# A change to a kernel

A Trainium2 kernel in raw Bass. Each change is traced through the code before it is run; then its result is given, and at the end why.

## The inputs

From the reference program:

~~~python
kernel_name = 'mk_xattn_ffn_d2_seqx_r4_3a98b7'
~~~

The reference program's inputs, by name, type and shape:

~~~text
x: float32 [4, 512, 512]
ctx_2048: float32 [4, 512, 512]
mask_BxS2_bk0: bool [4, 512]
L0_ffn_gate_w: float32 [1408, 512]
L0_ffn_up_w: float32 [1408, 512]
L0_ffn_down_w: float32 [512, 1408]
L0_ffn_gate_s: float32 [1408]
L0_ffn_up_s: float32 [1408]
L0_ffn_down_s: float32 [512]
L1_ffn_w_gate: float32 [2048, 512]
L1_ffn_w_up: float32 [2048, 512]
L1_ffn_w_down: float32 [512, 2048]
~~~

## The kernel

This version passes the check below. Parts that the changes do not touch are left out, as marked.

~~~python
import concourse.bass as bass
from concourse import mybir
from contextlib import ExitStack
T, D, B, S2 = 2048, 512, 4, 512
I0, I1 = 1408, 2048
P = 128
NT = T // P
TPB = NT // B
KD = D // P
C0, C1 = I0 // P, I1 // P
FP8_MAX, ACT_FLOOR, W_FLOOR = 448.0, 1e-4, 1e-6
Q_EPS, LN_EPS = 1e-5, 1e-5
# ... lines 13 to 15 left out
EXPONENT = 0x7F800000
# ... lines 17 to 19 left out
def fused_blocks(nc, x, ctx_t, ctx_n, mask, gate_t, up_t, down_t, gate_s, up_s, down_s,
                 wg_t, wu_t, wd_t, had512, had128, eye, half, out):
    fp32, bf16, fp16 = mybir.dt.float32, mybir.dt.bfloat16, mybir.dt.float16
    i32, u8 = mybir.dt.int32, mybir.dt.uint8
    ALU = mybir.AluOpType
    ACT = mybir.ActivationFunctionType
    AX = mybir.AxisListType
    RMAX, RADD = bass.bass_isa.ReduceOp.max, bass.bass_isa.ReduceOp.add
    with ExitStack() as ctx:
        def sb(name, shape, dt=fp32):
            return ctx.enter_context(nc.sbuf_tensor(name, shape, dt))
        def sem(name):
            return ctx.enter_context(nc.semaphore(name))
        X = sb("X", [P, NT, D])
        H512 = sb("H512", [P, KD, D], fp16)
        H128 = sb("H128", [P, P])
# ... lines 36 to 46 stand in the diff
        one_bf = sb("one_bf", [1, P], bf16)
        one_f = sb("one_f", [1, P])
        mbias = sb("mbias", [1, B * S2], bf16)
        vrow = sb("vrow", [1, B])
        valid = sb("valid", [P, B])
        wabs = sb("wabs", [P, 3, NT])
        wsum = sb("wsum", [P, 3])
        wtot = sb("wtot", [P, 3])
        wscale = sb("wscale", [P, 3])
        thr = sb("thr", [P, 3])
        nthr = sb("nthr", [P, 3])
        cmx = sb("cmx", [P, B, 16])
        cmxa = sb("cmxa", [P, B, 16])
        csafe = sb("csafe", [P, B, 16])
        cinv = sb("cinv", [P, B, 16])
        csd = sb("csd", [P, B, 16])
        KB = 256
        arena = sb("arena", [P, 161 * KB])
        def cut(kb, words, dt=fp32):
            a = arena[:, int(kb * KB):int(kb * KB) + words]
            return a if dt == fp32 else a.bitcast(dt)
        gW = cut(0, 2816, fp16).rearrange("p (k i) -> p k i", k=KD)
        uW = cut(11, 2816, fp16).rearrange("p (k i) -> p k i", k=KD)
# ... lines 70 to 96 stand in the diff
        W1 = cut(34, 12 * 1024, bf16).rearrange("p (n w) -> p n w", n=12)
        ctxs = cut(96, 16384).rearrange("p (e t k m) -> p e t k m", e=B, t=2, k=KD)
        c_xn = [cut(2 * u, 512) for u in range(2)]
        c_xT = [cut(4 + 2 * u, 512).rearrange("p (k m) -> p k m", k=KD) for u in range(2)]
        c_p = [cut(8 + 2 * u, 512) for u in range(2)]
        c_pT = [cut(12 + 2 * u, 512).rearrange("p (k m) -> p k m", k=KD) for u in range(2)]
        HA = [cut(82 + 8 * u, 2048) for u in range(2)]
        HB = cut(98, 2048)
        HC = [cut(106 + 8 * u, 2048) for u in range(2)]
# ... lines 106 to 117 left out
        a_sm = sb("a_sm", [P, 2, 5, KD])
# ... lines 119 to 122 left out
        def bank(i):
            return ps[:, i, :]
        def bank4(i):
            return ps[:, i, :].rearrange("p (k m) -> p k m", k=4)
        x_in = [sem(f"x_in{e}") for e in range(B)]
        cT_in, const_in, row_in, had_in = [sem(f"cT_in{e}") for e in range(B)], sem("const_in"), sem("row_in"), sem("had_in")
        w0_in, c_round, c_pround = sem("w0_in"), sem("c_round"), sem("c_pool_round")
        w1a_in = [sem("w1a_in0"), sem("w1a_in1")]
        w1a_done = sem("w1a_done")
        w1_in = [sem("w1_in0"), sem("w1_in1")]
        w1_mark, w1_done = sem("w1_mark"), sem("w1_done")
        prep, prep0, wdq_r, eye16 = sem("prep"), sem("prep0"), sem("wdq_ready"), sem("eye16")
        bc_ps, bc_sb = sem("bc_ps"), sem("bc_sb")
        c_amax, c_all, c_step = sem("c_amax"), sem("c_all"), sem("c_step")
        st_step, st_rstd = {}, {}
        for g in "abcd":
            st_step[g], st_rstd[g] = sem(g + "_stat"), sem(g + "_rstd")
        a_xn_r, a_smalls, a_v_r, a_round, a_xdq_r, a_tp, a_xT_r, a_mm, a_add = (
            sem("a_" + n) for n in ("xn_ready", "smalls", "v_ready", "rounding", "xdq_ready", "transposed", "xT_ready", "product", "added"))
        b_xn_r, b_tp, b_xh_r, b_xl_r, b_gu, b_sil_r, b_h_r, b_hh_r, b_hl_r, b_dn, b_scaled, b_add = (
            sem("b_" + n) for n in ("xn_ready", "transposed", "xh_ready", "xl_ready", "gate_up", "silu", "hidden", "hid_hi", "hid_lo", "down", "scaled", "added"))
        ctx2_in = sem("ctx2_in")
# ... lines 145 to 154 left out
        def tile_of(t, j):
            return t[:, bass.ds(j, 1), :].rearrange("p a d -> p (a d)")
        def wait(eng, s, v):
            if not isinstance(v, int) or v > 0:
                eng.wait_ge(s, v)
        def tiles(eng, body, lead, lag):
            first = lag + 2 + lag % 2
            end = NT - lead - (NT - lead) % 2
            for k in range(-lead, first):
                body(k, k % 2)
            with eng.Fori(first // 2, end // 2) as pair:
                for u in range(2):
                    body(2 * pair + u, u)
            for k in range(end, NT + lag):
                body(k, k % 2)
        def blocks(t, e):
            return t[:, e, :, :].rearrange("p k (n m) -> p (k n) m", m=P)
        def flat(t, e):
            return t[:, e, :, :].rearrange("p k m -> p (k m)")
        def spread(t, e):
            return t[:, e, :].unsqueeze(2).to_broadcast([P, 16, P])
        def on(j):
            return not isinstance(j, int) or 0 <= j < NT
        block = ctx.enter_context(nc.Block())
        w1_src = [w.rearrange("(k p) i -> p k i", p=P) for w in (wg_t, wu_t)] + [wd_t.rearrange("(c p) n -> p c n", p=P)]
        def w1_chunk(n):
            if n < 8:
                return w1_src[n // 4][:, n % 4, :]
# ... lines 183 to 198 stand in the diff
                for i in range(2):
# ... lines 200 to 222 stand in the diff
            sp.wait_ge(out_done, 16 * B)
# ... lines 224 to 261 stand in the diff
                if s == 0:
                    pool.wait_ge(d_h_r, 4 * j + 4)
# ... lines 264 to 267 left out
                a, b = (t.rearrange("p (a t w) -> p a t w", t=2, w=P << s) for t in (src, dst))
                nc.gpsimd.tensor_tensor(b[:, :, 1, :], a[:, :, 0, :], a[:, :, 1, :], ALU.subtract).then_inc(d_bfs, 1)
# ... lines 270 to 277 left out
            tiles(pool, d_body, 2, 1)
        def bf_bank(i):
            return ps[:, i, :].bitcast(bf16).rearrange("p (c m) -> p c m", c=8)
        qT_bank = ps[:, 4, 0:256].bitcast(bf16).rearrange("p (k m) -> p k m", k=KD)
        def used(c, n):
# ... lines 283 to 321 stand in the diff
                    wait(act, b_h_r, used(c, n))
# ... lines 323 to 340 stand in the diff
                    act.wait_ge(c_tp, k + 2)
                    wait(act, c_sc, k)
                    nc.scalar.activation(c_xT[w], bank4(w), ACT.Copy).then_inc(c_xT_r, 1)
                if on(k - 1):
                    act.wait_ge(c_ptp, k)
                    wait(act, c_ro, k - 2)
                    nc.scalar.activation(c_pT[w], bank4(4 + w), ACT.Copy).then_inc(c_pT_r, 1)
                if on(k):
                    act.wait_ge(c_neg, 2 * k + 2)
                    wait(act, c_ptp, k - 1)
                    wait(act, c_norm, 2 * k - 2)
# ... lines 352 to 358 stand in the diff
                act.wait_ge(d_gu, i + 1)
                wait(act, d_h_r, i - 1)
                nc.scalar.activation(d_sil[n % 2], bank(2 * (n % 2)), ACT.Silu, scale=f_sm[:, u, 4:5]).then_inc(d_sil_r, 1)
            def d_body(k, u):
                w = 1 - u
                front, mid, back, out_part = on(k + 1), on(k), on(k - 2), on(k - 3)
# ... lines 365 to 402 left out
                if back:
# ... lines 404 to 406 left out
                    for i in range(2):
                        nc.scalar.activation(yr[:, 1024 * i:1024 * i + 1024], Y[:, 1024 * i:1024 * i + 1024], ACT.Copy,
                                             bias=ROUND_INT, scale=y_sm[:, u, 7:8]).then_inc(d_yr, 1)
            act.wait_ge(c_add, NT)
            tiles(act, d_body, 1, 3)
        @block.vector
# ... lines 413 to 436 stand in the diff
                V.reciprocal(cinv[:, e, :], csafe[:, e, :]).then_inc(c_step, 1)
# ... lines 438 to 461 stand in the diff
                V.tensor_reduce(a, a_xn[u].rearrange("p (b m) -> p b m", m=P), AX.X, ALU.max,
                                apply_absolute_value=True).then_inc(a_smalls, 1)
                dve.wait_ge(a_smalls, n + 1)
                V.tensor_scalar(safe, a, ACT_FLOOR, None, ALU.max).then_inc(a_smalls, 1)
                dve.wait_ge(a_smalls, n + 2)
                V.reciprocal(inv, safe).then_inc(a_smalls, 1)
# ... lines 468 to 475 stand in the diff
                dve.wait_ge(a_round, n + 1)
                V.tensor_scalar(a_grid, a_pow, E4M3_LEAST, ROUND_E4M3, ALU.max, ALU.mult).then_inc(a_round, 1)
                dve.wait_ge(a_round, n + 2)
                V.tensor_tensor(a_t, a_v[u], a_grid, ALU.add).then_inc(a_round, 1)
# ... lines 480 to 531 stand in the diff
                    wait(dve, b_dn, 4 * g)
                V.tensor_tensor(hl[:, c, :], b_h[c % 2], hh[:, c, :], ALU.subtract).then_inc(b_hl_r, 1)
            def round_weights(n, u, i):
                dve.wait_ge(w1_in[u], (n - u) * 8 + 16)
                wait(dve, w1_done, n - 1)
                V.tensor_scalar(b_mark[u], w1raw[u], nthr[:, bass.ds(i, 1)], None, ALU.is_lt).then_inc(w1_mark, 1)
# ... lines 538 to 544 stand in the diff
                    wait(dve, b_hl_r, used(c, n))
                    V.scalar_tensor_tensor(b_h[c % 2], bank(2 * (c % 2) + 1), us[:, c:c + 1], b_sil[c % 2],
# ... lines 547 to 581 stand in the diff
                    stats("c", k + 2, u)
                if on(k - 1):
# ... lines 584 to 587 left out
                    dve.wait_ge(c_norm, 2 * k - 1)
                    V.tensor_tensor(c_sm[:, w, 4:5], c_sm[:, w, 3:4], valid[:, bass.ds(e, 1)], ALU.mult).then_inc(c_norm, 1)
# ... lines 590 to 595 stand in the diff
                    V.tensor_reduce(c_sm[:, u, 0:1], bank(2 + u), AX.X, ALU.max, negate=True).then_inc(c_neg, 1)
                    dve.wait_ge(c_neg, 2 * k + 1)
                    V.tensor_scalar(c_sm[:, u, 1:2], c_sm[:, u, 0:1], SM_SCALE, None, ALU.mult).then_inc(c_neg, 1)
                if on(k - 1):
                    dve.wait_ge(c_norm, 2 * k)
                    dve.wait_ge(c_ro, k)
# ... lines 602 to 608 stand in the diff
                dve.wait_ge(d_sil_r, i + 1)
# ... lines 610 to 612 left out
                V.scalar_tensor_tensor(HA[u][:, D * n:D * n + D], bank(2 * (n % 2) + 1), f_sm[:, u, 5:6], d_sil[n % 2],
                                       ALU.mult, ALU.mult).then_inc(d_h_r, 1)
            def butterfly(j, u, s):
                src, dst = (HA[u], HB, HA[u], HB)[s], (HB, HA[u], HB, HC[u])[s]
# ... lines 617 to 701 left out
            dve.wait_ge(c_add, NT)
            tiles(dve, d_body, 2, 3)
        @block.tensor
        def _(pe):
            M = nc.tensor.matmul
            def transposes(dst, src, eye_sb, done):
# ... lines 708 to 732 stand in the diff
                    for i, W in enumerate((gW, uW)):
                        for b in range(KD):
                            for part in (xhT, xlT):
# ... lines 736 to 766 stand in the diff
                    pe.wait_ge(c_xn_r, k + 2)
                    wait(pe, c_xT_r, k)
                    transposes(bank4(w), c_xn[w], I32[:, :], c_tp)
                if on(k - 1):
                    pe.wait_ge(c_p_r, k)
                    wait(pe, c_pT_r, k - 2)
                    transposes(bank4(4 + w), c_p[w], I32[:, :], c_ptp)
                if on(k):
# ... lines 775 to 779 left out
                    for b in range(KD):
                        last = M(bank(2 + u), c_xT[u][:, b, :],
# ... lines 782 to 802 left out
            def d_body(k, u):
# ... lines 804 to 835 left out
                if front:
                    pe.wait_ge(d_xl_r, k + 2)
                    wait(pe, d_add, k - 2)
                    for b in range(KD):
                        for part in (d_xh, d_xl):
                            last = M(bank(5), part[:, b, :], H512[:, b, :],
# ... lines 842 to 845 left out
                if back:
                    for n in range(4):
# ... lines 848 to 850 left out
                        for b in range(4):
                            last = M(bank(6 + n % 2)[:, b * P:b * P + P], hT[:, 4 * n + b, :], H128[:, :], start=True, stop=True)
                        last.then_inc(d_y, 1)
                if front:
                    pe.wait_ge(d_q_r, k + 2)
# ... lines 856 to 861 stand in the diff
            tiles(pe, d_body, 1, 3)
# ... lines 863 to 895 left out
~~~

## The check

Each version is built for the chip and then run in the instruction-level simulator with its race detector on. The run must end, and the outputs must be finite and agree with the reference within bounds. A version can fail by a data race, a semaphore race, a deadlock, NaN or inf, wrong values, a read of memory that it has not written, or a refusal by the build. The simulator fills memory that was never written with NaN and refuses most reads of bytes that still belong to an earlier tile. The race detector takes semaphore waits and drains, with what follows from them, as order. Queue order serves between TensorE's matmuls and transposes, except in the row-tile case below; on another engine it does not order a compute instruction's write after an earlier compute instruction's read, whatever the distance. It also counts as data races, when nothing orders them, two engines on one PSUM bank and 32-partition quadrant, reads included; two matmuls from different row tiles of one tiling mode into one bank and quadrant; and two Pool instructions in which different Q7 cores both read or both write the same 16 partitions, the cores being counted from each operand's start partition. A wait on an engine's compute instruction covers its earlier compute instructions. Most reads of SBUF or PSUM bytes last written under another tensor's name are refused, padding included.

## Change 1, to the kernel above

~~~diff
--- before.py
+++ after.py
@@ -36,11 +36,11 @@
         I32 = sb("I32", [P, P])
         I16 = sb("I16", [P, P], bf16)
         mhalf = sb("mhalf", [P, 1])
-        bn = sb("bn", [P, 2, 6])
-        mv = sb("mv", [P, 2, 2])
-        carrier = sb("carrier", [P, 2])
-        ve = sb("ve", [P, 2, 1])
-        rstd = sb("rstd", [P, 2, 1])
+        bn, mv, carrier, ve, rstd = {}, {}, {}, {}, {}
+        for r in ("a", "b"):
+            bn[r], mv[r], carrier[r] = sb("bn_" + r, [P, 2, 6]), sb("mv_" + r, [P, 2, 2]), sb("carrier_" + r, [P, 2])
+            ve[r], rstd[r] = sb("ve_" + r, [P, 2, 1]), sb("rstd_" + r, [P, 2, 1])
+        room = {"a": "a", "b": "b", "c": "a", "d": "b"}
         gs = sb("gs", [P, C0])
         us = sb("us", [P, C0])
         ds_bc = sb("ds_bc", [P, D])
@@ -70,27 +70,27 @@
         dW = cut(22, 2816, fp16).rearrange("p (c n) -> p c n", c=C0)
         mrow = cut(156, 512).bitcast(u8)[0:1, :]
         ds_row = cut(158, 512)[0:1, :]
-        ctxT = cut(34, 8192).rearrange("p (e k m) -> p e k m", e=B, k=KD)
-        wdq = cut(66, 8192).rearrange("p (e k m) -> p e k m", e=B, k=KD)
-        a_xn = [cut(106 + 2 * u, 512) for u in range(2)]
-        a_v = [cut(110 + 2 * u, 512) for u in range(2)]
-        a_pow = cut(114, 512)
-        a_grid = cut(116, 512)
-        a_t = cut(118, 512)
-        a_q = [cut(120 + 2 * u, 512) for u in range(2)]
-        a_xdq = [cut(124 + 2 * u, 512) for u in range(2)]
-        a_xT = [cut(128 + 2 * u, 512).rearrange("p (k m) -> p k m", k=KD) for u in range(2)]
-        w1a = [cut(132 + 6 * u, 1536).rearrange("p (w m) -> p w m", w=3) for u in range(2)]
-        hh = cut(82, 2816, fp16).rearrange("p (c m) -> p c m", c=C0)
-        hl = cut(93, 2816, fp16).rearrange("p (c m) -> p c m", c=C0)
-        xhT = cut(104, 1024, fp16).rearrange("p (k m) -> p k m", k=KD)
-        xlT = cut(108, 1024, fp16).rearrange("p (k m) -> p k m", k=KD)
-        b_xn = [cut(112 + 2 * t, 512) for t in range(4)]
-        b_sil = [cut(120 + 2 * u, 512) for u in range(2)]
-        b_h = [cut(124 + 2 * u, 512) for u in range(2)]
-        b_tmp = [cut(128 + 2 * u, 512) for u in range(2)]
-        b_mark = [cut(132 + 4 * u, 1024, bf16) for u in range(2)]
-        w1raw = [cut(144 + 8 * u, 2048) for u in range(2)]
+        ctxT = cut(96, 4096).rearrange("p (e k m) -> p e k m", e=2, k=KD)
+        wdq = cut(112, 4096).rearrange("p (e k m) -> p e k m", e=2, k=KD)
+        a_xn = [cut(128 + 2 * u, 512) for u in range(2)]
+        a_v = [cut(132 + 2 * u, 512) for u in range(2)]
+        a_pow = cut(136, 512)
+        a_grid = cut(138, 512)
+        a_t = cut(140, 512)
+        a_q = [cut(142 + 2 * u, 512) for u in range(2)]
+        a_xdq = [cut(146 + 2 * u, 512) for u in range(2)]
+        a_xT = [cut(150 + 2 * u, 512).rearrange("p (k m) -> p k m", k=KD) for u in range(2)]
+        w1a = [cut(84 + 6 * u, 1536).rearrange("p (w m) -> p w m", w=3) for u in range(2)]
+        hh = cut(34, 2816, fp16).rearrange("p (c m) -> p c m", c=C0)
+        hl = cut(45, 2816, fp16).rearrange("p (c m) -> p c m", c=C0)
+        xhT = cut(56, 1024, fp16).rearrange("p (k m) -> p k m", k=KD)
+        xlT = cut(60, 1024, fp16).rearrange("p (k m) -> p k m", k=KD)
+        b_xn = [cut(64 + 2 * t, 512) for t in range(4)]
+        b_sil = [cut(72 + 2 * u, 512) for u in range(2)]
+        b_h = [cut(76 + 2 * u, 512) for u in range(2)]
+        b_tmp = [cut(80 + 2 * u, 512) for u in range(2)]
+        b_mark = [cut(16 + 4 * u, 1024, bf16) for u in range(2)]
+        w1raw = [cut(24, 2048), cut(84, 2048)]
         Wg = cut(34, 4096, bf16).rearrange("p (k i) -> p k i", k=KD)
         Wu = cut(50, 4096, bf16).rearrange("p (k i) -> p k i", k=KD)
         Wd = cut(66, 4096, bf16).rearrange("p (c n) -> p c n", c=C1)
@@ -183,16 +183,25 @@
             return w1_src[2][:, 4 * (n - 8):4 * (n - 8) + 4, :]
         @block.sync
         def _(sp):
-            for e in range(B):
-                sp.dma_start(ctxT[:, e, :, :], ctx_t[e].rearrange("(k p) m -> p k m", p=P)).then_inc(cT_in[e], 16)
+            for dst, src in ((I32[:, :], eye), (mhalf[:, :], half)):
+                sp.dma_start(dst, src).then_inc(const_in, 16)
+            for dst, src in ((gs[:, :], gate_s), (us[:, :], up_s), (ds_row[:, :], down_s), (cut(156, 512).bitcast(i32)[0:1, :], mask)):
+                sp.dma_start(dst, src).then_inc(row_in, 16)
+            def ctx_load(e):
+                if e >= 2:
+                    sp.wait_ge(wdq_r, e - 1)
+                sp.dma_start(ctxT[:, e % 2, :, :], ctx_t[e].rearrange("(k p) m -> p k m", p=P)).then_inc(cT_in[e], 16)
+            def x_load(e):
                 sp.dma_start(X[:, TPB * e:TPB * e + TPB, :], x_v[:, TPB * e:TPB * e + TPB, :]).then_inc(x_in[e], 16)
-                if e == 0:
-                    for dst, src in ((I32[:, :], eye), (mhalf[:, :], half)):
-                        sp.dma_start(dst, src).then_inc(const_in, 16)
+            ctx_load(0)
+            x_load(0)
+            sp.wait_ge(w0_in, 48)
+            ctx_load(1)
+            x_load(1)
             for dst, src in ((H128[:, :], had128), (H512[:, :, :], had512.rearrange("(k p) m -> p k m", p=P))):
                 sp.dma_start(dst, src).then_inc(had_in, 16)
-            for dst, src in ((gs[:, :], gate_s), (us[:, :], up_s), (ds_row[:, :], down_s), (cut(156, 512).bitcast(i32)[0:1, :], mask)):
-                sp.dma_start(dst, src).then_inc(row_in, 16)
+            x_load(2)
+            x_load(3)
             def w1a_load(k):
                 if k >= 2:
                     sp.wait_ge(w1a_done, 3 * (k - 1))
@@ -200,23 +209,25 @@
                     sp.dma_start(w1a[k % 2][:, i, :], w1_src[i][:, k // 4, D * (k % 4):D * (k % 4) + D]).then_inc(w1a_in[k % 2], 16)
                 sp.dma_start(w1a[k % 2][:, 2, :], w1_src[2][:, k, :]).then_inc(w1a_in[k % 2], 16)
             for k in range(NT):
+                if k == 2:
+                    ctx_load(2)
+                elif k == 6:
+                    ctx_load(3)
                 w1a_load(k)
+            sp.wait_ge(prep0, 4)
+            sp.wait_ge(bc_sb, 2)
             sp.wait_ge(a_add, NT)
-            sp.wait_ge(bc_sb, 2)
-            for n in range(12):
-                if n >= 2:
-                    sp.wait_ge(w1_done, n - 1)
-                elif n == 0:
-                    sp.wait_ge(w1a_done, 3 * NT)
-                sp.dma_start(w1raw[n % 2], w1_chunk(n)).then_inc(w1_in[n % 2], 16)
-            sp.wait_ge(w1_done, 12)
             for e in range(B):
-                if e == 1:
-                    sp.wait_ge(b_add, NT)
                 if e:
                     sp.wait_ge(ctx2_in, 32 * e)
                 for t, src in enumerate((ctx_t, ctx_n)):
                     sp.dma_start(ctxs[:, B - 1 - e, t, :, :], src[e].rearrange("(k p) m -> p k m", p=P)).then_inc(ctx2_in, 16)
+            sp.wait_ge(w1a_done, 3 * NT)
+            sp.wait_ge(b_add, NT)
+            for n in range(12):
+                if n >= 2:
+                    sp.wait_ge(w1_done, n - 1)
+                sp.dma_start(w1raw[n % 2], w1_chunk(n)).then_inc(w1_in[n % 2], 16)
             for j in range(0, NT, TPB):
                 sp.wait_ge(d_add, j + TPB)
                 sp.dma_start(out_v[:, j:j + TPB, :], X[:, j:j + TPB, :]).then_inc(out_done, 16)
@@ -224,38 +235,54 @@
         @block.gpsimd
         def _(pool):
             def root(g, j, u):
+                r = room[g]
                 pool.wait_ge(st_step[g], 4 * j + 4)
-                nc.gpsimd.tensor_tensor(rstd[:, u, :], ve[:, u, :], mhalf[:, :], ALU.pow).then_inc(st_rstd[g], 1)
+                nc.gpsimd.tensor_tensor(rstd[r][:, u, :], ve[r][:, u, :], mhalf[:, :], ALU.pow).then_inc(st_rstd[g], 1)
             def maxima(e):
                 pool.wait_ge(c_amax, e + 1)
                 nc.gpsimd.partition_all_reduce(cmxa[:, e, :], cmx[:, e, :], P, RMAX).then_inc(c_all, 1)
             def context_rounding(e, step):
-                n = 3 * (e - 1)
-                if step == 0:
-                    pool.wait_ge(wdq_r, e)
-                    pool.wait_ge(c_step, 7 * e + 7)
-                    nc.gpsimd.tensor_tensor(flat(wdq, e), flat(wdq, e), flat(ctxT, e), ALU.add).then_inc(c_pround, 1)
-                elif step == 1:
-                    pool.wait_ge(c_pround, 2 * e - 1)
-                    nc.gpsimd.tensor_tensor(flat(wdq, e), flat(wdq, e), flat(ctxT, e), ALU.subtract).then_inc(c_pround, 1)
-                else:
-                    pool.wait_ge(c_pround, 2 * e)
-                    nc.gpsimd.tensor_tensor(blocks(wdq, e), blocks(wdq, e), spread(csd, e), ALU.mult).then_inc(wdq_r, 1)
+                n = 8 * (e - 1)
+                w, grid = wdq[:, e % 2, :, :], ctxT[:, e % 2, :, :]
+                for b in range(KD):
+                    if step == 0:
+                        pool.wait_ge(c_step, 7 * e + 7)
+                        nc.gpsimd.tensor_tensor(w[:, b, :], w[:, b, :], grid[:, b, :], ALU.add).then_inc(c_pround, 1)
+                    elif step == 1:
+                        pool.wait_ge(c_pround, n + b + 1)
+                        nc.gpsimd.tensor_tensor(w[:, b, :], w[:, b, :], grid[:, b, :], ALU.subtract).then_inc(c_pround, 1)
+                    else:
+                        pool.wait_ge(c_pround, n + 4 + b + 1)
+                        part = w[:, b, :].rearrange("p (n m) -> p n m", m=P)
+                        last = nc.gpsimd.tensor_tensor(part, part, spread(csd, e)[:, 4 * b:4 * b + 4, :], ALU.mult)
+                if step == 2:
+                    last.then_inc(wdq_r, 1)
             pool.wait_ge(const_in, 32)
             maxima(0)
-            for j in range(NT):
-                if 3 <= j < B + 2:
-                    maxima(j - 2)
-                root("a", j, j % 2)
-                if j == 3:
-                    for dst, src in ((gW, gate_t.rearrange("(k p) i -> p k i", p=P)), (uW, up_t.rearrange("(k p) i -> p k i", p=P)),
-                                     (dW, down_t.rearrange("(c p) n -> p c n", p=P))):
-                        pool.dma_start(dst, src).then_inc(w0_in, 16)
-                if 3 <= j < 12:
-                    context_rounding((j - 3) // 3 + 1, (j - 3) % 3)
+            root("a", 0, 0)
+            for dst, src in ((gW, gate_t.rearrange("(k p) i -> p k i", p=P)), (uW, up_t.rearrange("(k p) i -> p k i", p=P)),
+                             (dW, down_t.rearrange("(c p) n -> p c n", p=P))):
+                pool.dma_start(dst, src).then_inc(w0_in, 16)
+            for t in range(1, 4):
+                root("a", t, t % 2)
+            for t in range(4):
+                root("b", t, t % 2)
+            for g in range(3):
+                e, j = g + 1, 4 * g + 4
+                if g == 0:
+                    maxima(1)
+                for t in range(4):
+                    root("a", j + t, t % 2)
+                    if t < 3:
+                        context_rounding(e, t)
+                root("b", j, 0)
+                root("b", j + 1, 1)
+                if e + 1 < B:
+                    maxima(e + 1)
+                root("b", j + 2, 0)
+                root("b", j + 3, 1)
             pool.wait_ge(prep, 1)
             nc.gpsimd.partition_all_reduce(wtot[:, :], wsum[:, :], P, RADD).then_inc(prep, 1)
-            tiles(pool, lambda k, u: on(k) and root("b", k, u), 0, 0)
             tiles(pool, lambda k, u: on(k) and root("c", k, u), 0, 0)
             def butterfly(j, u, s):
                 src, dst = (HA[u], HB, HA[u], HB)[s], (HB, HA[u], HB, HC[u])[s]
@@ -283,39 +310,44 @@
             return n - 1 if c >= 2 else (n, n - 2)[c]
         @block.scalar
         def _(act):
-            def a_body(k, u):
-                if on(k + 1):
-                    w = 1 - u
-                    act.wait_ge(a_smalls, 5 * (k + 1) + 5)
-                    wait(act, a_round, 4 * k)
-                    for b in range(KD):
-                        nc.scalar.activation(a_v[w][:, b * P:b * P + P], a_xn[w][:, b * P:b * P + P], ACT.Copy,
-                                             scale=a_sm[:, w, 3, b:b + 1]).then_inc(a_v_r, 1)
-                if on(k):
-                    act.wait_ge(a_round, 4 * k + 4)
-                    wait(act, a_tp, k - 1)
-                    for b in range(KD):
-                        nc.scalar.activation(a_xdq[u][:, b * P:b * P + P], a_q[u][:, b * P:b * P + P], ACT.Copy,
-                                             scale=a_sm[:, u, 4, b:b + 1]).then_inc(a_xdq_r, 1)
-                    act.wait_ge(a_tp, k + 1)
-                    wait(act, a_mm, k - 1)
-                    nc.scalar.activation(a_xT[u], bank4(u), ACT.Copy).then_inc(a_xT_r, 1)
-                    act.wait_ge(w1a_in[u], 48 * (k // 2) + 48 if isinstance(k, int) else 24 * (k - u) + 48)
-                    for i in range(3):
-                        nc.scalar.activation(w1a[u][:, i, :], w1a[u][:, i, :], ACT.Abs,
-                                             accum_out=wabs[:, i, bass.ds(k, 1)]).then_inc(w1a_done, 1)
-            tiles(act, a_body, 1, 0)
-            def b_evac(g, t):
-                act.wait_ge(b_tp, 4 * g + t + 1)
+            def a_scale(j):
+                u = j % 2
+                act.wait_ge(a_smalls, 5 * j + 5)
+                wait(act, a_round, 4 * j - 4)
+                for b in range(KD):
+                    nc.scalar.activation(a_v[u][:, b * P:b * P + P], a_xn[u][:, b * P:b * P + P], ACT.Copy,
+                                         scale=a_sm[:, u, 3, b:b + 1]).then_inc(a_v_r, 1)
+            def a_back(j):
+                u = j % 2
+                act.wait_ge(a_round, 4 * j + 4)
+                wait(act, a_tp, j - 1)
+                for b in range(KD):
+                    nc.scalar.activation(a_xdq[u][:, b * P:b * P + P], a_q[u][:, b * P:b * P + P], ACT.Copy,
+                                         scale=a_sm[:, u, 4, b:b + 1]).then_inc(a_xdq_r, 1)
+            def a_evac(j):
+                act.wait_ge(a_tp, j + 1)
+                wait(act, a_mm, j - 1)
+                nc.scalar.activation(a_xT[j % 2], bank4(4), ACT.Copy).then_inc(a_xT_r, 1)
+            def weight_sums(k):
+                if k >= NT:
+                    return
+                act.wait_ge(w1a_in[k % 2], 48 * (k // 2) + 48)
+                for i in range(3):
+                    nc.scalar.activation(w1a[k % 2][:, i, :], w1a[k % 2][:, i, :], ACT.Abs,
+                                         accum_out=wabs[:, i, k:k + 1]).then_inc(w1a_done, 1)
+            def b_evac(j):
+                t = j % 4
+                act.wait_ge(b_tp, j + 1)
                 if t == 0:
-                    wait(act, b_gu, C0 * g)
-                nc.scalar.activation(xhT[:, :, t * P:t * P + P], bank4(4 + t % 2), ACT.Copy).then_inc(b_xh_r, 1)
+                    wait(act, b_gu, C0 * (j // 4))
+                nc.scalar.activation(xhT[:, :, t * P:t * P + P], bank4(t), ACT.Copy).then_inc(b_xh_r, 1)
             def b_high(g, c):
                 act.wait_ge(b_h_r, C0 * g + c + 1)
                 if c == 0:
                     wait(act, b_dn, 4 * g)
                 nc.scalar.activation(hh[:, c, :], b_h[c % 2], ACT.Copy).then_inc(b_hh_r, 1)
-            def b_group(g, last):
+            def b_group(g):
+                j, more = 4 * g + 4, g + 1 < B
                 for c in range(C0):
                     n = C0 * g + c
                     act.wait_ge(b_gu, n + 1)
@@ -323,18 +355,44 @@
                     nc.scalar.activation(b_sil[c % 2], bank(2 * (c % 2)), ACT.Silu, scale=gs[:, c:c + 1]).then_inc(b_sil_r, 1)
                     if c >= 1:
                         b_high(g, c - 1)
+                    if more:
+                        if c in (0, 1, 3):
+                            weight_sums(6 * g + (0, 1, 3).index(c))
+                        if c in (2, 4, 6, 8):
+                            a_scale(j + c // 2 - 1)
+                        if c in (5, 7, 9):
+                            a_back(j + (c - 5) // 2)
+                        if c in (6, 8, 10):
+                            a_evac(j + (c - 6) // 2)
                 b_high(g, C0 - 1)
-                if not last:
-                    for t in range(4):
-                        b_evac(g + 1, t)
-            act.wait_ge(a_add, NT)
+                if more:
+                    a_back(j + 3)
+                    weight_sums(6 * g + 3)
+                    a_evac(j + 3)
+                    weight_sums(6 * g + 4)
+                    b_evac(j)
+                    b_evac(j + 1)
+                    weight_sums(6 * g + 5)
+                    b_evac(j + 2)
+                    b_evac(j + 3)
+            a_scale(0)
+            a_back(0)
+            a_evac(0)
+            a_scale(1)
+            a_back(1)
+            a_evac(1)
+            a_scale(2)
+            a_back(2)
+            a_evac(2)
+            a_scale(3)
+            a_back(3)
+            b_evac(0)
+            a_evac(3)
+            for t in range(1, 4):
+                b_evac(t)
             act.wait_ge(row_in, 64)
-            for t in range(4):
-                b_evac(0, t)
-            b_group(0, False)
-            with act.Fori(1, 3) as g:
-                b_group(g, False)
-            b_group(3, True)
+            for g in range(B):
+                b_group(g)
             def c_body(k, u):
                 w = 1 - u
                 if on(k + 1):
@@ -352,7 +410,6 @@
                     nc.scalar.activation(c_p[u], bank(2 + u), ACT.Exp, bias=c_sm[:, u, 1:2], scale=SM_SCALE,
                                          accum_out=c_sm[:, u, 2:3]).then_inc(c_p_r, 1)
             act.wait_ge(b_add, NT)
-            act.wait_ge(w1_done, 12)
             tiles(act, c_body, 1, 1)
             def d_silu(k, u, n):
                 i = 4 * k + n
@@ -413,24 +470,24 @@
         def _(dve):
             V = nc.vector
             def stats(g, j, u):
-                s = st_step[g]
+                s, r = st_step[g], room[g]
                 wait(dve, s, 4 * j - 4)
                 wait(dve, st_rstd[g], j - 1)
-                V.bn_stats(bn[:, u, :], tile_of(X, j)).then_inc(s, 1)
+                V.bn_stats(bn[r][:, u, :], tile_of(X, j)).then_inc(s, 1)
                 dve.wait_ge(s, 4 * j + 1)
-                V.memset(carrier[:, u:u + 1], 0.0).then_inc(s, 1)
-                V.bn_aggr(mv[:, u, :], bn[:, u, :]).then_inc(s, 1)
+                V.memset(carrier[r][:, u:u + 1], 0.0).then_inc(s, 1)
+                V.bn_aggr(mv[r][:, u, :], bn[r][:, u, :]).then_inc(s, 1)
                 dve.wait_ge(s, 4 * j + 3)
-                V.tensor_scalar(ve[:, u, :], mv[:, u, 1:2], LN_EPS, None, ALU.add).then_inc(s, 1)
+                V.tensor_scalar(ve[r][:, u, :], mv[r][:, u, 1:2], LN_EPS, None, ALU.add).then_inc(s, 1)
             def norm(g, j, u, dst, ready):
+                r = room[g]
                 dve.wait_ge(st_rstd[g], j + 1)
-                V.tensor_scalar(dst, tile_of(X, j), mv[:, u, 0:1], rstd[:, u, :], ALU.subtract, ALU.mult).then_inc(ready, 1)
-            dve.wait_ge(const_in, 32)
-            V.tensor_copy(I16[:, :], I32[:, :]).then_inc(eye16, 1)
+                V.tensor_scalar(dst, tile_of(X, j), mv[r][:, u, 0:1], rstd[r][:, u, :], ALU.subtract, ALU.mult).then_inc(ready, 1)
+            def context_max(e):
+                dve.wait_ge(cT_in[e], 16)
+                V.tensor_reduce(cmx[:, e, :], blocks(ctxT, e % 2), AX.X, ALU.max, apply_absolute_value=True).then_inc(c_amax, 1)
             def context_scales(e):
                 n = 7 * e
-                dve.wait_ge(cT_in[e], 16)
-                V.tensor_reduce(cmx[:, e, :], blocks(ctxT, e), AX.X, ALU.max, apply_absolute_value=True).then_inc(c_amax, 1)
                 dve.wait_ge(c_all, e + 1)
                 V.tensor_scalar(csafe[:, e, :], cmxa[:, e, :], W_FLOOR, None, ALU.max).then_inc(c_step, 1)
                 dve.wait_ge(c_step, n + 1)
@@ -438,24 +495,34 @@
                 V.tensor_scalar(csd[:, e, :], csafe[:, e, :], 1.0 / FP8_MAX, None, ALU.mult).then_inc(c_step, 1)
                 dve.wait_ge(c_step, n + 3)
                 V.tensor_scalar(cinv[:, e, :], cinv[:, e, :], FP8_MAX, None, ALU.mult).then_inc(c_step, 1)
+            def context_scaled(e):
+                wait(dve, a_mm, 4 * e - 4)
+                dve.wait_ge(c_step, 7 * e + 4)
+                V.tensor_tensor(blocks(wdq, e % 2), blocks(ctxT, e % 2), spread(cinv, e), ALU.mult).then_inc(c_step, 1)
             def context_grid(e):
-                n = 7 * e + 4
+                n, grid = 7 * e + 5, flat(ctxT, e % 2)
                 dve.wait_ge(c_step, n)
-                V.tensor_tensor(blocks(wdq, e), blocks(ctxT, e), spread(cinv, e), ALU.mult).then_inc(c_step, 1)
+                V.tensor_scalar(grid.bitcast(i32), flat(wdq, e % 2).bitcast(i32), EXPONENT, None, ALU.bitwise_and).then_inc(c_step, 1)
                 dve.wait_ge(c_step, n + 1)
-                grid = flat(ctxT, e)
-                V.tensor_scalar(grid.bitcast(i32), flat(wdq, e).bitcast(i32), EXPONENT, None, ALU.bitwise_and).then_inc(c_step, 1)
-                dve.wait_ge(c_step, n + 2)
                 V.tensor_scalar(grid, grid, E4M3_LEAST, ROUND_E4M3, ALU.max, ALU.mult).then_inc(c_step, 1)
-            context_scales(0)
-            context_grid(0)
-            dve.wait_ge(c_step, 7)
-            V.tensor_tensor(flat(wdq, 0), flat(wdq, 0), flat(ctxT, 0), ALU.add).then_inc(c_round, 1)
-            dve.wait_ge(c_round, 1)
-            V.tensor_tensor(flat(wdq, 0), flat(wdq, 0), flat(ctxT, 0), ALU.subtract).then_inc(c_round, 1)
-            dve.wait_ge(c_round, 2)
-            V.tensor_tensor(blocks(wdq, 0), blocks(wdq, 0), spread(csd, 0), ALU.mult).then_inc(wdq_r, 1)
-            def a_scales(j, u):
+            def first_rounding(step):
+                if step == 0:
+                    dve.wait_ge(c_step, 7)
+                    V.tensor_tensor(flat(wdq, 0), flat(wdq, 0), flat(ctxT, 0), ALU.add).then_inc(c_round, 1)
+                elif step == 1:
+                    dve.wait_ge(c_round, 1)
+                    V.tensor_tensor(flat(wdq, 0), flat(wdq, 0), flat(ctxT, 0), ALU.subtract).then_inc(c_round, 1)
+                else:
+                    dve.wait_ge(c_round, 2)
+                    V.tensor_tensor(blocks(wdq, 0), blocks(wdq, 0), spread(csd, 0), ALU.mult).then_inc(wdq_r, 1)
+            def a_stats(j):
+                dve.wait_ge(x_in[j // 4], 16)
+                stats("a", j, j % 2)
+            def a_norm(j):
+                u = j % 2
+                wait(dve, a_v_r, 4 * j - 4)
+                wait(dve, a_xdq_r, 4 * j - 4)
+                norm("a", j, u, a_xn[u], a_xn_r)
                 n = 5 * j
                 a, safe, inv, to8, back = (a_sm[:, u, i, :] for i in range(5))
                 dve.wait_ge(a_xn_r, j + 1)
@@ -468,8 +535,8 @@
                 V.tensor_scalar(back, safe, 1.0 / FP8_MAX, None, ALU.mult).then_inc(a_smalls, 1)
                 dve.wait_ge(a_smalls, n + 4)
                 V.tensor_scalar(to8, inv, FP8_MAX, None, ALU.mult).then_inc(a_smalls, 1)
-            def a_rounding(j, u):
-                n = 4 * j
+            def a_rounding(j):
+                u, n = j % 2, 4 * j
                 dve.wait_ge(a_v_r, 4 * j + 4)
                 wait(dve, a_round, n)
                 V.tensor_scalar(a_pow.bitcast(i32), a_v[u].bitcast(i32), EXPONENT, None, ALU.bitwise_and).then_inc(a_round, 1)
@@ -480,52 +547,73 @@
                 dve.wait_ge(a_round, n + 3)
                 wait(dve, a_xdq_r, 4 * j - 4)
                 V.tensor_tensor(a_q[u], a_t, a_grid, ALU.subtract).then_inc(a_round, 1)
-            def a_body(k, u):
-                w = 1 - u
-                if isinstance(k, int) and 1 <= k < B:
-                    context_scales(k)
-                    context_grid(k)
-                if isinstance(k, int) and 1 < k <= B:
-                    dve.wait_ge(x_in[k - 1], 16)
-                if on(k + 2):
-                    stats("a", k + 2, u)
-                if on(k):
-                    a_rounding(k, u)
-                if on(k + 1):
-                    wait(dve, a_v_r, 4 * k)
-                    wait(dve, a_xdq_r, 4 * k)
-                    norm("a", k + 1, w, a_xn[w], a_xn_r)
-                    a_scales(k + 1, w)
-                if on(k - 2):
-                    dve.wait_ge(a_mm, k - 1)
-                    V.tensor_tensor(tile_of(X, k - 2), tile_of(X, k - 2), bank(2 + u), ALU.add).then_inc(a_add, 1)
-            dve.wait_ge(x_in[0], 16)
-            tiles(dve, a_body, 2, 2)
+            def a_residual(j):
+                dve.wait_ge(a_mm, j + 1)
+                V.tensor_tensor(tile_of(X, j), tile_of(X, j), bank(5), ALU.add).then_inc(a_add, 1)
+            def b_stats(j):
+                dve.wait_ge(a_add, j + 1)
+                stats("b", j, j % 2)
+            def b_norm(j):
+                wait(dve, b_tp, j - 3)
+                norm("b", j, j % 2, b_xn[j % 4], b_xn_r)
+            def b_low(j):
+                t = j % 4
+                dve.wait_ge(b_xh_r, j + 1)
+                V.tensor_tensor(xlT[:, :, t * P:t * P + P], bank4(t), xhT[:, :, t * P:t * P + P],
+                                ALU.subtract).then_inc(b_xl_r, 1)
             V.memset(one_f[:, :], 1.0).then_inc(prep0, 1)
             V.memset(one_bf[:, :], 1.0).then_inc(prep0, 1)
+            dve.wait_ge(const_in, 32)
+            V.tensor_copy(I16[:, :], I32[:, :]).then_inc(eye16, 1)
             dve.wait_ge(row_in, 64)
             V.tensor_reduce(vrow[:, :], mrow[:, :].rearrange("p (e m) -> p e m", e=B), AX.X, ALU.max).then_inc(prep0, 1)
             V.tensor_scalar(mbias[:, :], mrow[:, :], 1.0, -MASKED, ALU.subtract, ALU.mult).then_inc(prep0, 1)
             dve.wait_ge(bc_ps, 1)
             V.tensor_copy(ds_bc[:, :], bank(7)).then_inc(bc_sb, 1)
             V.tensor_copy(valid[:, :], bank(6)[:, 0:B]).then_inc(bc_sb, 1)
-            dve.wait_ge(w1a_done, 3 * NT)
-            V.tensor_reduce(wsum[:, :], wabs[:, :, :], AX.X, ALU.add).then_inc(prep, 1)
-            dve.wait_ge(prep, 2)
-            V.tensor_scalar(wscale[:, :], wtot[:, :], 1.0 / (D * I1), Q_EPS, ALU.mult, ALU.max).then_inc(prep, 1)
-            dve.wait_ge(prep, 3)
-            V.tensor_scalar(thr[:, :], wscale[:, :], 0.5, None, ALU.mult).then_inc(prep, 1)
-            V.tensor_scalar(nthr[:, :], wscale[:, :], -0.5, None, ALU.mult).then_inc(prep, 1)
-            def b_stats(g, t):
-                stats("b", 4 * g + t, t % 2)
-            def b_norm(g, t):
-                wait(dve, b_tp, 4 * g + t - 3)
-                norm("b", 4 * g + t, t % 2, b_xn[t], b_xn_r)
-            def b_low(g, t):
-                j = 4 * g + t
-                dve.wait_ge(b_xh_r, j + 1)
-                V.tensor_tensor(xlT[:, :, t * P:t * P + P], bank4(4 + t % 2), xhT[:, :, t * P:t * P + P],
-                                ALU.subtract).then_inc(b_xl_r, 1)
+            context_max(0)
+            a_stats(0)
+            context_scales(0)
+            a_norm(0)
+            context_scaled(0)
+            context_grid(0)
+            a_stats(1)
+            first_rounding(0)
+            a_rounding(0)
+            first_rounding(1)
+            a_norm(1)
+            first_rounding(2)
+            a_stats(2)
+            a_rounding(1)
+            a_norm(2)
+            a_stats(3)
+            a_rounding(2)
+            a_residual(0)
+            a_norm(3)
+            b_stats(0)
+            a_rounding(3)
+            b_norm(0)
+            a_residual(1)
+            b_stats(1)
+            b_norm(1)
+            a_residual(2)
+            b_stats(2)
+            b_norm(2)
+            b_low(0)
+            a_residual(3)
+            b_stats(3)
+            b_low(1)
+            b_norm(3)
+            b_low(2)
+            b_low(3)
+            def weight_scales():
+                dve.wait_ge(w1a_done, 3 * NT)
+                V.tensor_reduce(wsum[:, :], wabs[:, :, :], AX.X, ALU.add).then_inc(prep, 1)
+                dve.wait_ge(prep, 2)
+                V.tensor_scalar(wscale[:, :], wtot[:, :], 1.0 / (D * I1), Q_EPS, ALU.mult, ALU.max).then_inc(prep, 1)
+                dve.wait_ge(prep, 3)
+                V.tensor_scalar(thr[:, :], wscale[:, :], 0.5, None, ALU.mult).then_inc(prep, 1)
+                V.tensor_scalar(nthr[:, :], wscale[:, :], -0.5, None, ALU.mult).then_inc(prep, 1)
             def h_low(g, c):
                 dve.wait_ge(b_hh_r, C0 * g + c + 1)
                 if c == 0:
@@ -538,7 +626,18 @@
                 dve.wait_ge(w1_mark, n + 1)
                 V.scalar_tensor_tensor(W1[:, bass.ds(n, 1), :].rearrange("p a w -> p (a w)"), w1raw[u], thr[:, bass.ds(i, 1)],
                                        b_mark[u], ALU.is_gt, ALU.subtract).then_inc(w1_done, 1)
-            def b_group(g, last):
+            def b_down(j):
+                t = j % 4
+                dve.wait_ge(b_dn, j + 1)
+                wait(dve, b_add, j - 1)
+                V.tensor_tensor(b_tmp[t % 2], bank(6 + t % 2), ds_bc[:, :], ALU.mult).then_inc(b_scaled, 1)
+                dve.wait_ge(b_scaled, j + 1)
+                V.tensor_tensor(tile_of(X, j), tile_of(X, j), b_tmp[t % 2], ALU.add).then_inc(b_add, 1)
+            def b_group(g):
+                j, more = 4 * g + 4, g + 1 < B
+                if g == 0:
+                    context_max(1)
+                    context_scales(1)
                 for c in range(C0):
                     n = C0 * g + c
                     dve.wait_ge(b_sil_r, n + 1)
@@ -547,35 +646,56 @@
                                            ALU.mult, ALU.mult).then_inc(b_h_r, 1)
                     if c >= 1:
                         h_low(g, c - 1)
-                    if not last:
+                    if more:
+                        if c in (4, 6, 8, 10):
+                            a_rounding(j + (c - 4) // 2)
+                        if c in (8, 10):
+                            a_residual(j + (c - 8) // 2)
+                        if c in (0, 2, 4, 6):
+                            a_stats(j + c // 2)
                         if c in (1, 3, 5, 7):
-                            b_stats(g + 1, c // 2)
-                        if c in (2, 4, 6, 8):
-                            b_norm(g + 1, c // 2 - 1)
-                            round_weights(4 * g + c // 2 - 1, (c // 2 - 1) % 2, g)
+                            a_norm(j + c // 2)
+                        if c == 9:
+                            b_stats(j)
+                            b_norm(j)
+                        if g == 0 and c == 0:
+                            context_scaled(1)
+                        if g == 0 and c == 1:
+                            context_grid(1)
+                    elif c == 2:
+                        weight_scales()
                 h_low(g, C0 - 1)
-                if not last:
+                if more:
+                    e = g + 2
+                    b_stats(j + 1)
+                    if e < B:
+                        context_max(e)
+                    b_norm(j + 1)
+                    b_down(j - 4)
+                    if e < B:
+                        context_scales(e)
+                    a_residual(j + 2)
+                    b_stats(j + 2)
+                    if e < B:
+                        context_scaled(e)
+                    b_norm(j + 2)
+                    b_down(j - 3)
+                    if e < B:
+                        context_grid(e)
+                    a_residual(j + 3)
+                    b_stats(j + 3)
+                    b_low(j)
+                    b_low(j + 1)
+                    b_norm(j + 3)
+                    b_down(j - 2)
+                    b_low(j + 2)
+                    b_low(j + 3)
+                    b_down(j - 1)
+                else:
                     for t in range(4):
-                        b_low(g + 1, t)
-                for t in range(4):
-                    j = 4 * g + t
-                    dve.wait_ge(b_dn, j + 1)
-                    wait(dve, b_add, j - 1)
-                    V.tensor_tensor(b_tmp[t % 2], bank(6 + t % 2), ds_bc[:, :], ALU.mult).then_inc(b_scaled, 1)
-                    dve.wait_ge(b_scaled, j + 1)
-                    V.tensor_tensor(tile_of(X, j), tile_of(X, j), b_tmp[t % 2], ALU.add).then_inc(b_add, 1)
-            dve.wait_ge(a_add, NT)
-            dve.wait_ge(bc_sb, 2)
-            dve.wait_ge(prep, 5)
-            for t in range(4):
-                b_stats(0, t)
-                b_norm(0, t)
-            for t in range(4):
-                b_low(0, t)
-            b_group(0, False)
-            with dve.Fori(1, 3) as g:
-                b_group(g, False)
-            b_group(3, True)
+                        b_down(j - 4 + t)
+            for g in range(B):
+                b_group(g)
             def c_body(k, u):
                 w = 1 - u
                 if on(k + 2):
@@ -590,6 +710,8 @@
                 if on(k + 2):
                     wait(dve, c_tp, k + 1)
                     norm("c", k + 2, u, c_xn[u], c_xn_r)
+                if not isinstance(k, int) or 2 <= k < 14:
+                    round_weights(k - 2, u, (k - 2) // 4)
                 if on(k):
                     dve.wait_ge(c_sc, k + 1)
                     wait(dve, c_p_r, k - 1)
@@ -602,7 +724,7 @@
                     V.scalar_tensor_tensor(tile_of(X, k - 1), bank(6 + w), c_sm[:, w, 4:5], tile_of(X, k - 1),
                                            ALU.mult, ALU.add).then_inc(c_add, 1)
             dve.wait_ge(b_add, NT)
-            dve.wait_ge(w1_done, 12)
+            dve.wait_ge(prep, 5)
             tiles(dve, c_body, 2, 1)
             def d_hidden(k, u, n):
                 i = 4 * k + n
@@ -708,25 +830,35 @@
                 for b in range(KD):
                     last = nc.tensor.transpose(dst[:, b, :], src[:, b * P:b * P + P], eye_sb)
                 last.then_inc(done, 1)
-            def a_body(k, u):
-                pe.wait_ge(a_xdq_r, 4 * k + 4)
-                wait(pe, a_xT_r, k - 1)
-                transposes(bank4(u), a_xdq[u], I32[:, :], a_tp)
-                pe.wait_ge(a_xT_r, k + 1)
-                wait(pe, a_add, k - 1)
-                pe.wait_ge(wdq_r, k // 4 + 1)
+            def a_turn(j):
+                pe.wait_ge(a_xdq_r, 4 * j + 4)
+                wait(pe, a_xT_r, j)
+                transposes(bank4(4), a_xdq[j % 2], I32[:, :], a_tp)
+            def a_product(j):
+                e, u = j // 4, j % 2
+                pe.wait_ge(a_xT_r, j + 1)
+                wait(pe, a_add, j)
+                pe.wait_ge(wdq_r, e + 1)
                 for b in range(KD):
-                    last = M(bank(2 + u), a_xT[u][:, b, :],
-                             wdq[:, bass.ds(k // 4, 1), b, :].rearrange("p a m -> p (a m)"), start=(b == 0), stop=(b == KD - 1))
+                    last = M(bank(5), a_xT[u][:, b, :], wdq[:, e % 2, b, :], start=(b == 0), stop=(b == KD - 1))
                 last.then_inc(a_mm, 1)
-            pe.wait_ge(const_in, 32)
-            tiles(pe, a_body, 0, 0)
-            def b_transpose(g, t):
-                j = 4 * g + t
+            def b_turn(j):
+                g, t = j // 4, j % 4
                 pe.wait_ge(b_xn_r, j + 1)
-                wait(pe, b_xl_r, j - 1)
-                transposes(bank4(4 + t % 2), b_xn[t], I32[:, :], b_tp)
-            def b_group(g, last_group):
+                wait(pe, b_h_r, C0 * g)
+                transposes(bank4(t), b_xn[t], I32[:, :], b_tp)
+            def b_down(j):
+                g, t = j // 4, j % 4
+                wait(pe, b_scaled, j - 1)
+                for c in range(C0):
+                    if t == 0:
+                        pe.wait_ge(b_hl_r, C0 * g + c + 1)
+                    for part in (hh, hl):
+                        last = M(bank(6 + t % 2), part[:, c, t * P:t * P + P], dW[:, c, :],
+                                 start=(c == 0 and part is hh), stop=(c == C0 - 1 and part is hl))
+                last.then_inc(b_dn, 1)
+            def b_group(g):
+                j, more = 4 * g + 4, g + 1 < B
                 pe.wait_ge(b_xl_r, 4 * g + 4)
                 for c in range(C0):
                     wait(pe, b_h_r, used(c, C0 * g + c))
@@ -736,31 +868,42 @@
                                 last = M(bank(2 * (c % 2) + i), W[:, b, c * P:c * P + P], part[:, b, :],
                                          start=(b == 0 and part is xhT), stop=(b == KD - 1 and part is xlT))
                     last.then_inc(b_gu, 1)
-                if not last_group:
-                    for t in range(4):
-                        b_transpose(g + 1, t)
-                for t in range(4):
-                    wait(pe, b_scaled, 4 * g + t - 1)
-                    for c in range(C0):
-                        if t == 0:
-                            pe.wait_ge(b_hl_r, C0 * g + c + 1)
-                        for part in (hh, hl):
-                            last = M(bank(6 + t % 2), part[:, c, t * P:t * P + P], dW[:, c, :],
-                                     start=(c == 0 and part is hh), stop=(c == C0 - 1 and part is hl))
-                    last.then_inc(b_dn, 1)
+                    if more:
+                        if c in (6, 8, 10):
+                            a_turn(j + (c - 6) // 2)
+                        if c in (7, 9):
+                            a_product(j + (c - 7) // 2)
+                b_down(j - 4)
+                if more:
+                    a_product(j + 2)
+                    a_turn(j + 3)
+                b_down(j - 3)
+                if more:
+                    a_product(j + 3)
+                    b_turn(j)
+                    b_turn(j + 1)
+                b_down(j - 2)
+                if more:
+                    b_turn(j + 2)
+                    b_turn(j + 3)
+                b_down(j - 1)
             pe.wait_ge(prep0, 4)
             pe.wait_ge(row_in, 64)
             M(bank(7), one_f[:, :], ds_row[:, :], start=True, stop=True)
             M(bank(6)[:, 0:B], one_f[:, :], vrow[:, :], start=True, stop=True).then_inc(bc_ps, 1)
-            pe.wait_ge(a_add, NT)
+            pe.wait_ge(const_in, 32)
+            for t in range(3):
+                a_turn(t)
+                a_product(t)
+            b_turn(0)
+            a_turn(3)
+            a_product(3)
+            for t in range(1, 4):
+                b_turn(t)
             pe.wait_ge(w0_in, 48)
             pe.wait_ge(bc_sb, 2)
-            for t in range(4):
-                b_transpose(0, t)
-            b_group(0, False)
-            with pe.Fori(1, 3) as g:
-                b_group(g, False)
-            b_group(3, True)
+            for g in range(B):
+                b_group(g)
             def c_body(k, u):
                 w = 1 - u
                 if on(k + 1):
@@ -856,6 +999,7 @@
                     transposes(qT_bank, d_q, I16[:, :], d_qtp)
                 if mid:
                     gate_up(k, u, 3)
+            pe.wait_ge(w1_done, 12)
             pe.wait_ge(had_in, 32)
             pe.wait_ge(eye16, 1)
             pe.wait_ge(c_add, NT)
~~~

### Trace

1. The hunks, in order.
 - Statistics buffers `bn, mv, carrier, ve, rstd` split into rooms a and b; c uses a, d uses b.
 - Arena: `ctxT` 96–112, `wdq` 112–128 (two slots each), `a_*` 128–154, `w1a` 84–96, `hh` 34–45, `hl` 45–56, `xhT` 56–60, `xlT` 60–64, `b_xn` 64–72, `b_sil` 72–76, `b_h` 76–80, `b_tmp` 80–84, `b_mark` 16–24, `w1raw` 24–32 and 84–92.
 - SP: load order, `ctx_load` gating, `ctxs` before `w1raw`.
 - Pool: roots a and b interleaved with context rounding by k-block.
 - ACT, DVE, PE: stages a and b interleaved by group; weight rounding moved into stage c.
 - PE: a wait on `w1_done` before stage d.

2. Arena overlaps. `cut(kb, words)` uses KB=256 words, so 4096 words is 16 units and 1536 is 6. gW is 0–11, uW 11–22, dW 22–33, hh 34–45, hl 45–56, xhT 56–60, xlT 60–64, all disjoint. `w1a` ends at 96, ctxT at 112, wdq at 128, `a_xT` at 154; mrow 156–158 and ds_row 158–160 fit. The a and b sets are disjoint, as their concurrency needs.

3. Later reuse. W1 is 34 + 48 = 82 units end, over hh through `b_tmp` (80–84). `round_weights` runs on DVE after `dve.wait_ge(b_add, NT)`, which follows every b product, evacuation and DVE step. `b_mark` 16–24 lies on uW and dW, and `w1raw[0]` 24–32 on dW; SP waits `b_add, NT` before n=0, and b_add 16 follows b_dn 16. `w1raw[1]` 84–92 lies on w1a; SP waits `w1a_done, 3 * NT`. All close.

4. Stage c buffers. `c_xn` 0–4, `c_xT` 4–8, `c_p` 8–12, `c_pT` 12–16 lie on gW/uW, and `b_mark` starts at 16. c_xn is written by DVE after b_add NT. `ctxs` is cut(96, 16384): 96–160, over ctxT, wdq, a_*, mrow, ds_row. SP waits `prep0, 4` (mrow read), `bc_sb, 2` (ds_row read through bc_ps), `a_add, NT` (all a products, evacuations and xdq). w1a ends at 96, so no clash. The ctxT rounding for e=3 precedes a_mm. Closed.

5. `ctx2_in` counts: e=1 waits 32, after two loads of 16, and nothing else outstanding; clean. `c_body` consumers wait in left-out lines; the order of loads B-1-e is unchanged.

6. `w1_in` counts: n uses `w1_in[n % 2]`; n=2 waits w1_done 1. `round_weights(k - 2, u, (k - 2) // 4)` waits `(n - u) * 8 + 16`: n=0 gives 16, n=2 gives 32, n=3,u=1 gives 32. tiles with lead 2, lag 1: first = 1+2+1 = 4; end = 14 − 0 = 14. Static k = −2..3, loop pair 2..6 covers k=4..13, static 14..16. Rounding at k=2..13 gives n=0..11, twelve in all. The index `i`=(k−2)//4 with k an expression in the loop: `thr[:, bass.ds(i,1)]`, expression floor division. The earlier PE code used `bass.ds(k // 4, 1)` with k an expression, and k−2 is nonnegative from k=4. It is legal.

7. `b_mark[u]` reuse: `wait(dve, w1_done, n - 1)` at n=2 needs 1, so the reader n=0 is done. thr needs prep 5: reduce 1, Pool 2, wscale 3, thr 4, nthr 5; DVE waits `prep, 5`. Does PE in stage d see W1? `pe.wait_ge(w1_done, 12)` stands before `tiles(pe, d_body...)`. d_body buffers HA 82–98, HB 98, HC 106 overlap `w1raw[1]` 84–92 and ctxs; DVE and ACT wait `c_add, NT`. The final rounding at k=13 precedes c_add 16 on DVE, with w1_done incremented earlier and covered. Closed.

8. Is `prep0` at 4? memsets two, reduce one, mbias one: 4. PE waits it at the head, then bc_ps, and DVE waits bc_ps 1. PE needs row_in 64, issued first by SP. No cycle.

9. SP start. `ctx_load(0)`, `x_load(0)`, then `sp.wait_ge(w0_in, 48)`. Pool issues w0 after `maxima(0)` and `root("a",0,0)`. These need c_amax 1 (cT_in[0]) and a_stat 4 (x_in[0]); DVE `context_max(0)`, `a_stats(0)` come straight after the preamble. No cycle. `context_scales(0)` needs c_all 1. Good.

10. ctx slots. `ctx_load(2)` at k=2 waits wdq_r 1, the last use of ctxT slot 0 by first_rounding. wdq_r 1 is DVE's multiply, ordered after both additions that read ctxT. `ctx_load(3)` at k=6 waits wdq_r 2, by Pool for e=1. Before it SP passes `w1a_load` k=2..5, which wait w1a_done 3, 6, 9, 12. ACT weight_sums(0..5) happen in group 0; k=5 load needs weight_sums(3), done after `a_back(7)`; a_back(7) needs stage a for tile 7, using ctx 1 only. ctx 2 is needed by `context_max(2)` on DVE at end of group 0; it was issued at k=2, before w1a_load(2). ctx 3 issued after w1a_load(5), needing weight_sums(3), in group 0's tail: needs no context_max(2)? ACT tail then needs only a_back(7). `context_max(3)` comes in group 1's end. Fine.

11. Pool order. roots a1..3, b0..3, then g=0: `maxima(1)`, root a4, rounding(1,0), root a5, (1,1), a6, (1,2), a7, b4, b5, maxima(2), b6, b7. DVE group 0: `context_max(1)`, `context_scales(1)` (c_all 2, after roots b0..3, whose stats are earlier). c=0: a_stats(4), context_scaled(1); c=1: a_norm(4), context_grid(1). c=2 a_stats(5), which Pool reaches after rounding(1,0), needing c_step 14: 7e+7 = 14, grid gives 7+7. a_norm(5) waits Pool. DVE tail: b_stats(5), context_max(2), b_norm(5) waits rstd b 6, Pool b5 before maxima(2). Good. context_scales(2) needs c_all 3, after b5, before b6. Good.

12. Is c_step consistent? context_scales emits max, reciprocal, csd, cinv: 4; scaled 5; grid 6, 7. `context_grid` waits 7e+5, 7e+6. csd read after c_step 7e+7. Pool counts: n=8(e−1); step 1 waits n+b+1, step 2 n+4+b+1. `wdq_r` increments once per e on the last block; Pool SBUF per-core order: same partitions, same cores, with waits. The three earlier multiplies complete under the last's wait, since a wait on an engine's compute instruction covers its earlier compute instructions.

13. wdq reuse: `context_scaled(e)` waits a_mm 4e−4: for e=2, 4, products of e=0 done; slot 1 at e=3 waits 8. `wait` skips zero at e=1. At e=2 in group 0 tail, long past. For ctxT e=2 load, wdq unaffected.

14. PSUM banks. Stage a: bank 4 transposes, bank 5 product. b: banks 0–3 for gate/up and for b transposes (bank t), 6–7 down. `a_turn(j)` waits a_xT_r j; product waits a_add j. `b_turn` waits `b_h_r, C0*g`: g=1 waits 11, so group 0's banks all read by DVE and, through b_sil_r, by ACT. Gate/up of g waits b_xl_r 4g+4, after b_low read; ACT evacuated earlier. ACT and DVE on bank t: b_low waits b_xh_r. `used(c,n)` for c<2 gives n and n−2-type values, fine.

15. Initial PSUM: bank 7 and 6 read by DVE before bc_sb 2; PE waits bc_sb before b_group. Down waits `b_scaled, j-1`, j=2 needs 1. Closed.

16. Deadlock in a group, g=0. PE c=6: a_turn(4) needs a_xdq 20. ACT a_back(4) at c=5 needs a_round 20 from DVE a_rounding(4) at c=4, needing a_v_r 20 from ACT a_scale(4) at c=2, needing a_smalls 25 from DVE a_norm(4) c=1. DVE c=4 needs b_sil 5 and ACT c=4's b_high(3), fine. ACT c=6 a_evac(4) needs a_tp 5 from PE c=6, whose gate needs b_h_r used(6,6)=5. Fine. PE c=7 a_product(4) needs wdq_r 2: Pool rounding(1,2) follows root a6, stats at DVE c=4. DVE c=8: a_rounding(6), a_residual(4) needs a_mm 5. a_rounding(6) needs a_scale(6) at ACT c=6 after smalls 35 from DVE c=5. ACT c=6 places a_scale before a_evac. Good.

17. Tail. a_rounding(7) at c=10 needs a_scale(7) at ACT c=8, norm at c=7. a_residual(5) at DVE c=10 needs a_product(5) at PE c=9, needing a_evac(5) at ACT c=8, a_turn(5) PE c=8. PE c=9's a_product(5) waits a_add 5, DVE c=8. DVE c=10 h_low(9) needs ACT b_high(9) c=10. a_turn(6) at PE c=10 needs a_back(6) at ACT c=9, a_round 28 at DVE c=8. Fine. PE tail: b_down(0) needs b_hl_r 11; DVE h_low(10) before b_stats(5). `b_stats(j)` at c=9 needs a_add 5. b_down(0) on DVE before a_residual(6): PE a_product(6) follows b_down(0); fine. PE b_down(1), then a_product(7) waits a_add 7, DVE a_residual(6) before b_down(1): ok. b_turn(4) needs b_xn_r 5. DVE b_low(4) needs ACT b_evac(4) after weight_sums(4), whose load needs weight_sums(2). PE b_down(2) waits b_scaled 1; b_turn(6) before b_down(3); DVE b_norm(7) waits b_tp 4. ok.

18. Room sharing. Stage c uses room a on DVE after b_add NT, stage d room b after c_add; stats b waits its own roots. `mv` in c at j=0,1: earlier readers are DVE norm a, and `ve` was read by Pool, whose st_rstd a 16 DVE waited in norm. `bn[u]`/`mv[u]` rewrites have norm a completions seen through a_xn_r. `mv["a"][u]` for a_stats(j+2) is written after a_norm(j): a_smalls steps wait a_xn_r j+1. For b: b_stats(2) rewrites mv_b[0] read by b_norm(0), no wait by DVE on b_xn_r. Is the order given elsewhere?

19. b_norm(0) then a_residual(1) (waits a_mm 2), b_stats(1), b_norm(1), a_residual(2) waits a_mm 3, b_stats(2). Does a_mm 3 follow b_xn_r 1? PE prologue: turn/product 0, 1, 2, then b_turn(0). a_mm 3 precedes b_turn(0), so PE's wait on b_xn_r in b_turn(0) gives nothing here. The gap closes inside `b_stats`: it opens with `dve.wait_ge(a_add, j + 1)`. For j=2 that is the increment of `a_residual(2)`, issued on DVE after b_norm(0) and b_norm(1), and a wait on an engine's compute instruction covers its earlier compute instructions. The same holds at j=3 and at j=6 (a_residual(6) follows b_norm(5)).

20. Removed `pool.wait_ge(wdq_r, e)`: could Pool's second increment meet SP's wait for 1? Pool's e=1 work waits `c_step` 14, from DVE after `first_rounding(2)`, so the increments stay ordered.

21. Prologue. ACT a_back(3), b_evac(0), a_evac(3) matches PE b_turn(0), a_turn(3); b_norm(0) follows a_rounding(3) on DVE, and a_product(3) waits a_add 3, before b_low(0). No cycle.

22. Forecast: no fault found. The riskiest access is the rewrite of `mv["b"]` in `b_stats`, closed by `dve.wait_ge(a_add, j + 1)`. The arena lines left out (106–117) leave some doubt. A pass is expected.

Verdict before the run: it passes the check (chance of passing: 80 in 100).

### Result

The version passed the check. It also gave the right result on a Trainium2 chip.

## Why change 1 passed

A near version failed with a semaphore race:

~~~text
SemaphoreRace: PE (I-5604) waits for semaphore $159 ctx2_in >= 32, which can be met by SP (I-136) (incremented it to 16), SP (I-137) (incremented it to 32) and also by SP (I-142) (incremented it to 112), SP (I-143) (incremented it to 128): on hardware the wait may pass after either.
~~~

From that version to this one:

~~~diff
--- before.py
+++ after.py
@@ -219,4 +219,6 @@
             sp.wait_ge(a_add, NT)
             for e in range(B):
+                if e:
+                    sp.wait_ge(ctx2_in, 32 * e)
                 for t, src in enumerate((ctx_t, ctx_n)):
                     sp.dma_start(ctxs[:, B - 1 - e, t, :, :], src[e].rearrange("(k p) m -> p k m", p=P)).then_inc(ctx2_in, 16)
~~~

The eight context reloads of stage c share one semaphore, `ctx2_in`, each adding 16. This is where the near version broke. The change brings the loop forward and removes `if e == 1: sp.wait_ge(b_add, NT)`, a wait that used to stand between loads.

What keeps it right is `if e: sp.wait_ge(ctx2_in, 32 * e)`. Before pair e is issued, the earlier pairs have landed in full: 32, 64 and 96 for e = 1, 2, 3. No later load can contribute to 32, so that value means that the first pair has arrived.

The near version differs only by lacking those two lines. All eight loads could then be in flight. Its message shows the PE wait `ctx2_in >= 32` met by I-136 and I-137 (16, 32) but also by I-142 and I-143 (112, 128). The PE wait itself is in left-out lines, known from the message.

The rule is in the message and in the Trainium skill's DMA page: when DMAs in flight share a semaphore, early completions of a later one can fill the count before the earlier data has landed. The near version on a chip: not run.

The other suspected gap, rewriting `mv["b"]`, is closed by `dve.wait_ge(a_add, j + 1)`, which covers the earlier `b_norm` on the same engine. Inside `stats`, `dve.wait_ge(s, 4 * j + 1)` before `V.bn_aggr` closes it as well, because it waits on a `bn_stats` issued after that `b_norm`.

The trace in hindsight. The forecast was right. Step 5 closed the risk that the near run exposes: "e=1 waits 32, after two loads of 16, and nothing else outstanding". The recount agrees: two increments of 16 before each wait, 128 after eight loads. Step 19 rightly closed the rewrite of `mv["b"]`; step 22 ranked that access above `ctx2_in`, which is where the near version failed. Two details are wrong: in step 8 the `row_in` loads are issued after the two `const_in` loads, not first, and in step 10 one of the "both additions" that read `ctxT` is a subtraction. Steps 18 and 19 also overlooked that `stats` alone, through `dve.wait_ge(s, 4 * j + 1)`, already orders the rewrite of `mv["b"]`. Step 5 left the consumers' waits to left-out lines, of which the message shows one, `ctx2_in >= 32`. Step 22's doubt over unprinted arena lines is settled for this version by the simulator pass and the correct chip result.

To carry over. When a change moves a loop of DMAs that share one semaphore, or drops a wait inside it, check that each later group is issued only after the earlier groups' full count, or after the waits for it, so that no intermediate wait can be met by later loads.
